# A change to a kernel

A Trainium2 kernel in raw Bass. Each change is traced through the code before it is run; then its result is given, and at the end why.

## The reference

~~~python
import numpy as np
import jax
import jax.numpy as jnp
def _softmax(x, axis=-1):
    return jax.nn.softmax(x, axis=axis)
def _gelu(x):
    return jax.nn.gelu(x, approximate=True)
def _silu(x):
    return jax.nn.silu(x)
def _sigmoid(x):
    return jax.nn.sigmoid(x)
def _layernorm(x, axis=-1, eps=1e-05):
    m = jnp.mean(x, axis=axis, keepdims=True)
    v = jnp.var(x, axis=axis, keepdims=True)
    return (x - m) / jnp.sqrt(v + eps)
def _scatter_add(tgt, idx, src, axis=0):
    return tgt.at[idx].add(src)
def _segment_sum(src, seg, n):
    return jax.ops.segment_sum(src, seg, n)
kernel_name = 'mk_adj_ffn_d1_adj_r2_af7ca8'
def setup_inputs(seed: int=0):
    np.random.seed(seed)
    _w = jnp.asarray
    def _rec_inputs():
        import jax
        import jax.numpy as jnp
        _gk = jax.random.key(seed)
        x = 7.22e-05 + 1 * jax.random.normal(jax.random.fold_in(_gk, 1), (16, 512, 128), jnp.float32)
        _w = (1.0 + jnp.arange(512, dtype=jnp.float32)) ** (-0.5)
        _w = _w / _w.mean()
        _pij = jnp.clip(0.00390625 * _w[:, None] * _w[None, :], 0.0, 1.0)
        _a = jax.random.uniform(jax.random.fold_in(_gk, 2), (16, 512, 512)) < _pij
        adj = _a.astype(jnp.int32)
        return (x, adj)
    x, adj = _rec_inputs()
    def _L0_gnn_setup():
        import jax, jax.numpy as jnp
        import numpy as np
        B, N, IN_F, OUT_F = (32, 512, 128, 128)
        ALPHA = 0.2
        NEG_INF = -9000000000000000.0
        key = jax.random.key(seed)
        k1, k2, k3, k4 = jax.random.split(key, 4)
        h = jax.random.normal(k1, (B, N, IN_F), dtype=jnp.float32)
        adj = jax.random.randint(k2, (B, N, N), 0, 2, dtype=jnp.int32)
        W = jax.random.normal(k3, (OUT_F, IN_F), dtype=jnp.float32) * 0.05
        a = jax.random.normal(k4, (1, 2 * OUT_F), dtype=jnp.float32) * 0.05
        return {'h': h, 'adj': adj, 'W': W, 'a': a}
    _L0_gnn_all = _L0_gnn_setup()
    _L0_gnn_in = {k: v for k, v in _L0_gnn_all.items() if k in ('W', 'a')}
    del _L0_gnn_all
    def _L0_ffn_setup():
        import math
        import jax, jax.numpy as jnp
        import numpy as np
        CAPACITY_FACTOR = 1.25
        TOP_K = 2
        LN_EPS = 1e-05
        def _layer_norm(x, gamma, beta):
            mu = jnp.mean(x, axis=-1, keepdims=True)
            var = jnp.var(x, axis=-1, keepdims=True)
            return (x - mu) * jax.lax.rsqrt(var + LN_EPS) * gamma + beta
        key = jax.random.key(seed)
        ks = jax.random.split(key, 4)
        B, S, D, F, E = (8, 2048, 128, 256, 8)
        x = jax.random.normal(ks[0], (B, S, D), dtype=jnp.float32)
        Wr = jax.random.normal(ks[1], (D, E), dtype=jnp.float32) / np.sqrt(D)
        br = jnp.zeros((E,), jnp.float32)
        W1 = jax.random.normal(ks[2], (E, D, F), dtype=jnp.float32) / np.sqrt(D)
        b1 = jnp.zeros((E, F), jnp.float32)
        W2 = jax.random.normal(ks[3], (E, F, D), dtype=jnp.float32) / np.sqrt(F)
        b2 = jnp.zeros((E, D), jnp.float32)
        gamma = jnp.ones((D,), jnp.float32)
        beta = jnp.zeros((D,), jnp.float32)
        return {'x': x, 'Wr': Wr, 'br': br, 'W1': W1, 'b1': b1, 'W2': W2, 'b2': b2, 'gamma': gamma, 'beta': beta}
    _L0_ffn_all = _L0_ffn_setup()
    _L0_ffn_in = {k: v for k, v in _L0_ffn_all.items() if k in ('Wr', 'br', 'W1', 'b1', 'W2', 'b2', 'gamma', 'beta')}
    del _L0_ffn_all
    return {'x': x, 'adj': adj, 'L0_gnn_W': _L0_gnn_in['W'], 'L0_gnn_a': _L0_gnn_in['a'], 'L0_ffn_Wr': _L0_ffn_in['Wr'], 'L0_ffn_br': _L0_ffn_in['br'], 'L0_ffn_W1': _L0_ffn_in['W1'], 'L0_ffn_b1': _L0_ffn_in['b1'], 'L0_ffn_W2': _L0_ffn_in['W2'], 'L0_ffn_b2': _L0_ffn_in['b2'], 'L0_ffn_gamma': _L0_ffn_in['gamma'], 'L0_ffn_beta': _L0_ffn_in['beta']}
def reference(x, adj, L0_gnn_W, L0_gnn_a, L0_ffn_Wr, L0_ffn_br, L0_ffn_W1, L0_ffn_b1, L0_ffn_W2, L0_ffn_b2, L0_ffn_gamma, L0_ffn_beta):
    import jax
    import jax.numpy as jnp
    def _L0_gnn_ref(h, adj, W, a):
        import jax, jax.numpy as jnp
        import numpy as np
        B, N, IN_F, OUT_F = (32, 512, 128, 128)
        ALPHA = 0.2
        NEG_INF = -9000000000000000.0
        Wh = jnp.einsum('bni,oi->bno', h, W)
        a1 = a[0, :OUT_F]
        a2 = a[0, OUT_F:]
        si = Wh @ a1
        sj = Wh @ a2
        e = jax.nn.leaky_relu(si[:, :, None] + sj[:, None, :], negative_slope=ALPHA)
        attention = jnp.where(adj > 0, e, NEG_INF)
        attention = jax.nn.softmax(attention, axis=-1)
        h_prime = jnp.einsum('bij,bjo->bio', attention, Wh)
        return jax.nn.elu(h_prime)
    def _L0_ffn_ref(x, Wr, br, W1, b1, W2, b2, gamma, beta):
        import math
        import jax, jax.numpy as jnp
        import numpy as np
        CAPACITY_FACTOR = 1.25
        TOP_K = 2
        LN_EPS = 1e-05
        def _layer_norm(x, gamma, beta):
            mu = jnp.mean(x, axis=-1, keepdims=True)
            var = jnp.var(x, axis=-1, keepdims=True)
            return (x - mu) * jax.lax.rsqrt(var + LN_EPS) * gamma + beta
        B, S, D = x.shape
        E = Wr.shape[1]
        N = B * S
        K = TOP_K
        logits = jnp.mean(x, axis=1) @ Wr + br
        routing_weights = jax.nn.softmax(logits, axis=-1)
        capacity = float(math.ceil(N * CAPACITY_FACTOR / E))
        expected_loads = routing_weights.sum(axis=0) * (N / B)
        scale = jnp.where(expected_loads > capacity, capacity / expected_loads, 1.0)
        routing_weights = jax.nn.softmax(routing_weights * scale, axis=-1)
        rw_tok = jnp.broadcast_to(routing_weights[:, None, :], (B, S, E)).reshape(N, E)
        top_w, top_i = jax.lax.top_k(rw_tok, K)
        top_w = jax.nn.softmax(top_w, axis=-1)
        xf = x.reshape(N, D)
        h = jax.nn.gelu(jnp.einsum('nd,edf->enf', xf, W1) + b1[:, None, :], approximate=False)
        y = jnp.einsum('enf,efd->end', h, W2) + b2[:, None, :]
        w_dense = jnp.zeros((N, E), x.dtype).at[jnp.arange(N)[:, None], top_i].add(top_w)
        out = jnp.einsum('ne,end->nd', w_dense, y).reshape(B, S, D)
        out = _layer_norm(out + x, gamma, beta)
        return out
    x = x + _L0_gnn_ref(_layernorm(x, axis=-1), adj, L0_gnn_W, L0_gnn_a)
    x = x + _L0_ffn_ref(_layernorm(x, axis=-1), L0_ffn_Wr, L0_ffn_br, L0_ffn_W1, L0_ffn_b1, L0_ffn_W2, L0_ffn_b2, L0_ffn_gamma, L0_ffn_beta)
    return x
_drawn_inputs = setup_inputs
def setup_inputs(seed=0):
    import zlib
    import numpy as np
    out = dict(_drawn_inputs(seed))
    spreads = {'L0_ffn_br': (0.0, 0.1),
     'L0_ffn_b1': (0.0, 0.381),
     'L0_ffn_b2': (0.0, 0.28),
     'L0_ffn_gamma': (1.0, 0.2),
     'L0_ffn_beta': (0.0, 0.1)}
    factors = {}
    for name, (base, spread) in spreads.items():
        noise = np.random.default_rng([zlib.crc32(name.encode()), seed]).standard_normal(out[name].shape)
        drawn = base * np.exp(spread * noise) if base else spread * noise
        out[name] = jnp.asarray(drawn.astype(out[name].dtype))
    for name, factor in factors.items():
        out[name] = (out[name] * factor).astype(out[name].dtype)
    return out
~~~

## The kernel

This version passes the check below. Parts that the changes do not touch are left out, as marked.

~~~python
from contextlib import ExitStack
import concourse.bass as bass
from concourse import mybir
F32 = mybir.dt.float32
F32R = mybir.dt.float32r
BF16 = mybir.dt.bfloat16
I32 = mybir.dt.int32
U32 = mybir.dt.uint32
ALU = mybir.AluOpType
ACT = mybir.ActivationFunctionType
AX_X = mybir.AxisListType.X
P = 128
# ... lines 13 to 16 left out
TOP_K = 2
def gat_moe_kernel(nc, x, adj, gnn_w, gnn_a, w_router, b_router, w1, b1, w2, b2, gamma, beta, out):
    B, N, D = x.shape
    E, _, F = w1.shape
    T = N // P
    FC = F // P
    KC = TOP_K * FC
    WHX = D + 3
    BANK = 512
    assert D == P and N == BANK and T * T == 16 and B % 2 == 0 and B >= 8 and KC == 4
    capacity = float(-(-int(B * N * CAPACITY_FACTOR) // E))
# ... lines 28 to 30 left out
    with ExitStack() as ctx:
        def sb(name, shape, dt=F32):
            return ctx.enter_context(nc.sbuf_tensor(name, shape, dt))
        def psum(name, shape, dt=F32):
            return ctx.enter_context(nc.psum_tensor(name, shape, dt))
        def sem(name):
            return ctx.enter_context(nc.semaphore(name))
# ... lines 38 to 43 left out
        idle_in = sb("idle_in", [P, N], BF16)
# ... lines 45 to 82 left out
        wr_sb = sb("wr_sb", [P, E])
        br_sb = sb("br_sb", [B, E])
        b1_sb = sb("b1_sb", [E, F])
        b2_sb = sb("b2_sb", [E, D])
        expert_iota = sb("expert_iota", [B, E])
        r_logit = sb("r_logit", [B, E])
        r_scaled = sb("r_scaled", [B, E])
        r_exp = sb("r_exp", [B, E])
        r_weight = sb("r_weight", [B, E])
        r_scale = sb("r_scale", [B, E])
# ... lines 93 to 98 left out
        onehot = sb("onehot", [B, TOP_K, E])
        w_diag = sb("w_diag", [B, B, TOP_K])
        onehot_t = sb("onehot_t", [E, B, TOP_K])
        w_dense_t = sb("w_dense_t", [E, B])
        top_exp = sb("top_exp", [B, 2])
        r_neg = sb("r_neg", [B, 1])
        gate_bc = sb("gate_bc", [P, B * TOP_K])
        b1_sel = sb("b1_sel", [P, FC, B * TOP_K])
        b2_rows = sb("b2_rows", [B, D])
        b2_spread = nc.dram_tensor("b2_spread", [B, D], F32, kind="Internal")
        w1_parts = sb("w1_parts", [P, E, 2, F], F32R)
        w2r = [sb(f"w2r{i}", [P, TOP_K, FC, D]) for i in range(2)]
        w2s = [sb(f"w2s{i}", [P, TOP_K, FC, D]) for i in range(2)]
# ... lines 112 to 117 left out
            h_exp = early("h_exp", [P, T * D])
            x1_part = early("x1_part", [P, T * D])
# ... lines 120 to 126 stand in the diff
                 for buf in (logit, prob_t) for q in range(T)]
        zs, zn, out_sb, zg = spare[0:2], spare[2:4], spare[4:6], spare[6]
# ... lines 129 to 132 left out
        lt_ps = [banks[:, 4, :], banks[:, 5, :]]
# ... lines 134 to 177 left out
        s_x2t_ps = sem("x2_transposed")
        s_x2t = sem("x2t_ready")
        s_rps = sem("router_psum")
        s_rdve = sem("router_vector")
        s_ract = sem("router_scalar")
# ... lines 183 to 189 stand in the diff
        s_x2e = sem("x2_last_tiles")
        s_x2f = sem("x2_before_last_ready")
# ... lines 192 to 198 stand in the diff
        s_hid_ps = sem("hidden_in_psum")
        s_hid = sem("hidden_ready")
# ... lines 201 to 216 left out
        s_store = [sem("out_stored0"), sem("out_stored1")]
        router_steps = {}
# ... lines 219 to 226 stand in the diff
            def load_x(b):
                if b >= 4:
                    sp.wait_ge(s_x[b % 4], 16 * (b // 4))
                sp.dma_start(x_all[:, b, :].rearrange("p (t d) -> p t d", t=T), x_dram[b]).then_inc(s_x[b % 4], 16)
            def load_small():
                sp.dma_start(beta_less_one[:], beta.rearrange("(a d) -> a d", a=1).to_broadcast([P, D])).then_inc(s_gb, 16)
                sp.dma_start(gamma_bc[:], gamma.rearrange("(a d) -> a d", a=1).to_broadcast([P, D])).then_inc(s_gb, 16)
                sp.dma_start(wr_sb[:], w_router).then_inc(s_rw, 16)
                sp.dma_start(br_sb[:], b_router.rearrange("(a e) -> a e", a=1).to_broadcast([B, E])).then_inc(s_rw, 16)
                sp.dma_start(b1_sb[:], b1).then_inc(s_rw, 16)
                sp.dma_start(b2_sb[:], b2).then_inc(s_rw, 16)
            sp.dma_start(gnn_w_sb[:], gnn_w).then_inc(s_gw, 16)
            sp.dma_start(a_src[:], gnn_a[0:1, 0:D].rearrange("a d -> d a")).then_inc(s_gw, 16)
            sp.dma_start(a_dst[:], gnn_a[0:1, D:2 * D].rearrange("a d -> d a")).then_inc(s_gw, 16)
            load_x(0)
            load_x(1)
            sp.wait_ge(s_adj[0], 16)
            load_x(2)
            load_x(3)
            for b in range(4, B):
                sp.wait_ge(s_mask, b - 3)
                load_x(b)
                if b == 5:
                    sp.dma_start(w1_parts[:, :, 1, :].bitcast(F32), w1.rearrange("e p f -> p e f")).then_inc(s_w1raw, 16)
# ... lines 251 to 262 stand in the diff
                    sp.wait_ge(s_w2, TOP_K * (b - 1))
                for k in range(TOP_K):
# ... lines 265 to 280 stand in the diff
                    sp.wait_ge(s_o, b + 1)
                    sp.dma_start(out_dram[b], out_sb[par].rearrange("p (t d) -> p t d", t=T)).then_inc(s_store[par], 16)
            sp.wait_ge(s_o, B - 1)
            sp.dma_start(out_dram[END], out_sb[0].rearrange("p (t d) -> p t d", t=T)).then_inc(s_store[0], 16)
            for t in range(T):
                sp.wait_ge(s_o_last, t + 1)
                sp.dma_start(out_dram[B - 1, :, t, :], out_sb[1][:, t * D:(t + 1) * D]).then_inc(s_out_last, 16)
            sp.wait_ge(s_out_last, 16 * T)
            sp.wait_ge(s_store[0], 16 * (B // 2))
            sp.wait_ge(s_store[1], 16 * (B // 2 - 1))
        @block.gpsimd
        def _(pool):
# ... lines 293 to 297 left out
            nc.gpsimd.iota(expert_iota[:], pattern=[[1, E]], base=0, channel_multiplier=0,
# ... lines 299 to 304 left out
            def norms(b):
                first, second = b < B, 0 <= b - NORM_LAG <= END
                kinds = slice(0 if first else 1, 2 if second else 1)
# ... lines 308 to 333 left out
            def scale_x2(b):
# ... lines 335 to 337 left out
                pool.wait_ge(s_n2, 2 * b + 2)
                for t in range(T):
# ... lines 340 to 350 stand in the diff
                nc.gpsimd.tensor_scalar(veps2[:, pair], mv2[:, pair, 1], LN_EPS, 1.0, ALU.add, ALU.mult).then_inc(s_n2e, 1)
                pool.wait_ge(s_n2e, 1 + 2 * i)
                nc.gpsimd.tensor_tensor(rstd2[:, pair], veps2[:, pair], minus_half[:, pair], ALU.pow).then_inc(s_n2e, 1)
            def step(n):
                if 0 <= n + 3 <= END + NORM_LAG:
                    norms(n + 3)
                if 0 <= n - 2 <= END:
# ... lines 358 to 364 left out
            load_adj(2)
            norms(2)
# ... lines 367 to 374 stand in the diff
            pool.wait_ge(s_gb, 32)
            nc.gpsimd.tensor_scalar(beta_less_one[:], beta_less_one[:], -1.0, 1.0, ALU.add, ALU.mult).then_inc(s_const, 1)
            pool.wait_ge(s_const, 4)
            pool.wait_ge(s_idx, 1)
            e = pool.value_load(top_idx[0:1, 1:2], min_val=0, max_val=E - 1)
            pool.wait_ge(s_w1lo, 4)
            nc.gpsimd.tensor_copy(w1_pair[0][:, 1], w1_parts[:, e]).then_inc(s_pick[1], 1)
# ... lines 382 to 390 stand in the diff
                if b >= 1:
                    pool.wait_ge(s_pch3, base)
# ... lines 393 to 399 left out
                pool.wait_ge(s_pch3, base + 3)
                nc.gpsimd.tensor_tensor(nb3[par][:], nm3[:], rstd3[par][:], ALU.mult).then_inc(s_pch3, 1)
# ... lines 402 to 407 stand in the diff
            pool.wait_ge(s_pch3, 4 * (B - 1))
            pool.wait_ge(s_zn, T * (b - 1))
# ... lines 410 to 417 left out
        def _(dve):
            nc.vector.memset(idle_in[:], 1.0).then_inc(s_dconst, 1)
# ... lines 420 to 427 left out
            nc.vector.tensor_scalar(gnn_w_centred[:], gnn_w_sb[:], w_mean[:, 0:1], None, ALU.subtract).then_inc(s_centre, 1)
            def stats1(b):
                dve.wait_ge(s_x[b % 4], 16 * (b // 4) + 16)
                if b >= 2:
                    dve.wait_ge(s_norm, 2 * (b - 1))
                for t in range(0, T, 2):
                    nc.vector.bn_stats(bn12[b % 2][:, 0, t:t + 2, :].rearrange("p t k -> p (t k)"),
                                       x_all[:, b, t * D:(t + 2) * D].rearrange("p (t d) -> p d t", t=2)).then_inc(s_bn1, 1)
            def make_mask(b):
                dve.wait_ge(s_adj[b % 2], 16 * (b // 2) + 16)
                nc.vector.tensor_scalar(mask[:], adj_sb[b % 2][:], 0.0, -MASKED, ALU.is_le, ALU.mult).then_inc(s_mask, 1)
            def masked_max(b, t):
                if t == 0:
                    dve.wait_ge(s_mask, b + 1)
                    dve.wait_ge(s_dst, b + 1)
                nc.vector.tensor_tensor_reduce(out=masked_dst[b % 2][:, t, :], in0=mask[:, t, :], in1=dst_ps, scale=1.0,
                                               scalar=-3e38, op0=ALU.add, op1=ALU.max,
                                               accum_out=dst_max[:, t:t + 1]).then_inc(s_md, 1)
            def shift_max(b):
                dve.wait_ge(s_md, T * b + T)
                nc.vector.tensor_tensor(z_max[:], whx[b % 3][:, :, 1], dst_max[:], ALU.add).then_inc(s_shift, 1)
            def shift_row(b):
                dve.wait_ge(s_shift, 4 * b + 1)
                nc.vector.scalar_tensor_tensor(out=row_max[:], in0=z_max[:], scalar=ALPHA, in1=z_max[:], op0=ALU.mult,
                                               op1=ALU.max).then_inc(s_shift, 1)
            def shift_low(b):
                dve.wait_ge(s_shift, 4 * b + 2)
                if b >= 1:
                    dve.wait_ge(s_leaky, T * b)
                nc.vector.scalar_tensor_tensor(out=shift_neg[:], in0=whx[b % 3][:, :, 1], scalar=ALPHA, in1=row_max[:],
                                               op0=ALU.mult, op1=ALU.subtract).then_inc(s_shift, 1)
            def shift_high(b):
                dve.wait_ge(s_shift, 4 * b + 2)
                nc.vector.tensor_tensor(shift_pos[b % 2][:], whx[b % 3][:, :, 1], row_max[:], ALU.subtract).then_inc(s_shift, 1)
            def logits(b, t):
                if t == 0:
                    dve.wait_ge(s_shift, 4 * b + 4)
                dve.wait_ge(s_leaky, T * b + t + 1)
                if b >= 1:
                    dve.wait_ge(s_lt, T * (b - 1) + t + 1)
                nc.vector.scalar_tensor_tensor(out=logit[:, t, :], in0=masked_dst[b % 2][:, t, :],
                                               scalar=shift_pos[b % 2][:, t:t + 1], in1=leaky[:, t, :],
                                               op0=ALU.add, op1=ALU.max).then_inc(s_logit, 1)
            def invert_sums(b):
                if b >= 1:
                    dve.wait_ge(s_hatt, T * b)
                dve.wait_ge(s_av, T * b + T)
                nc.vector.reciprocal(inv_sum[:], av_ps[:, :, D]).then_inc(s_inv, 1)
            def residual_pos(b):
                dve.wait_ge(s_hatt, T * b + T)
                nc.vector.scalar_tensor_tensor(out=x1_part[:], in0=h_att[:].rearrange("p t d -> p (t d)"), scalar=0.0,
                                               in1=x_all[:, b, :], op0=ALU.max, op1=ALU.add).then_inc(s_x1p, 1)
            def residual_neg(b):
                dve.wait_ge(s_hexp, b + 1)
                dve.wait_ge(s_x1p, b + 1)
                nc.vector.scalar_tensor_tensor(out=x1_all[:, b, :], in0=h_exp[:], scalar=1.0, in1=x1_part[:],
                                               op0=ALU.min, op1=ALU.add).then_inc(s_x1, 1)
            def stats2(b):
                dve.wait_ge(s_x1, b + 1)
                if b >= 2:
                    dve.wait_ge(s_n2, 2 * (b - 1))
                for t in range(0, T, 2):
                    nc.vector.bn_stats(bn12[(b + NORM_LAG) % 2][:, 1, t:t + 2, :].rearrange("p t k -> p (t k)"),
                                       x1_all[:, b, t * D:(t + 2) * D].rearrange("p (t d) -> p d t", t=2)).then_inc(s_bn2, 1)
            def scale_x2_last(t):
                tile = slice(t * D, (t + 1) * D)
# ... lines 494 to 499 stand in the diff
                if 0 <= n + 4 <= B - 1:
                    stats1(n + 4)
                if 0 <= n <= B - 1:
                    shift_low(n)
                if 0 <= n - 2 <= END:
                    stats2(n - 2)
                if 0 <= n <= B - 1:
                    shift_high(n)
                if 0 <= n + 1 <= B - 1:
                    masked_max(n + 1, 0)
                if 0 <= n <= B - 1:
                    logits(n, 0)
                if 0 <= n <= B - 1:
                    logits(n, 1)
                if 0 <= n - 1 <= END:
                    invert_sums(n - 1)
                if 0 <= n + 1 <= B - 1:
                    masked_max(n + 1, 1)
                if 0 <= n <= B - 1:
                    logits(n, 2)
                if 0 <= n + 1 <= B - 1:
                    masked_max(n + 1, 2)
                if 0 <= n <= B - 1:
                    logits(n, 3)
                if 0 <= n + 1 <= B - 1:
                    masked_max(n + 1, 3)
                if 0 <= n - 1 <= END:
                    residual_pos(n - 1)
                if 0 <= n + 1 <= B - 1:
                    shift_max(n + 1)
                if 0 <= n + 2 <= B - 1:
                    make_mask(n + 2)
                if 0 <= n + 1 <= B - 1:
                    shift_row(n + 1)
            stats1(0)
            stats1(1)
            make_mask(0)
            for t in range(T):
                masked_max(0, t)
            shift_max(0)
# ... lines 540 to 551 stand in the diff
            masked_max(1, 2)
# ... lines 553 to 562 stand in the diff
                    dve.wait_ge(s_hid_ps, KC * (b - 1))
                dve.wait_ge(s_hi, b + 1)
                nc.vector.tensor_tensor(x2t_lo[par][:], x2t_all[:, b, :], x2t_hi[par][:].bitcast(F32),
                                        ALU.subtract).then_inc(s_x2lo, 1)
# ... lines 567 to 572 left out
            def residual_pos_tile(t):
                b, tile = B - 1, slice(t * D, (t + 1) * D)
# ... lines 575 to 577 left out
            def residual_neg_tile(t):
                b, tile = B - 1, slice(t * D, (t + 1) * D)
# ... lines 580 to 583 left out
            def stats_tile(t):
                b, tile = B - 1, slice(t * D, (t + 1) * D)
# ... lines 586 to 591 left out
            residual_neg(END)
            stats2(END)
# ... lines 594 to 608 left out
            aggregate_tile(2)
            residual_neg_tile(3)
            stats_tile(3)
# ... lines 612 to 617 stand in the diff
                ins.then_inc(s_rdve, 1)
                dve.wait_ge(s_rdve, rc[0])
# ... lines 620 to 630 left out
            link(nc.vector.scalar_tensor_tensor(out=r_logit[:], in0=r_ps[0:B, 0:E], scalar=1.0 / N, in1=br_sb[:],
# ... lines 632 to 635 left out
            split_x2t_lo(0)
            dve.wait_ge(s_ract, 1)
# ... lines 638 to 643 stand in the diff
            link(nc.vector.tensor_tensor(r_scaled[:], r_weight[:], r_scale[:], ALU.mult))
            link(nc.vector.max(top_val[:], r_scaled[:]))
# ... lines 646 to 650 left out
            for k in range(TOP_K):
# ... lines 652 to 656 left out
            link(nc.vector.tensor_scalar(top_w[:, 0:1], top_exp[:, 1:2], 1.0, r_s2[:, 3:4], ALU.subtract, ALU.mult))
            router_steps["difference"] = rc[0]
            dve.wait_ge(s_rps, 4)
            link(nc.vector.tensor_copy(onehot_t[:], r_ps[0:E, 0:TOP_K * B].rearrange("e (k b) -> e b k", k=TOP_K)))
# ... lines 661 to 665 left out
            for k in range(TOP_K):
# ... lines 667 to 669 left out
            link(nc.vector.tensor_copy(b1_sel[:], r2_ps[:, 64:64 + FC * B * TOP_K].rearrange("p (c n) -> p c n", c=FC)))
            router_steps["selected"] = rc[0]
            dve.wait_ge(s_rps, 6)
            link(nc.vector.tensor_copy(gate_bc[:], r_ps[:, 64:64 + B * TOP_K]))
            router_steps["spread"] = rc[0]
            link(nc.vector.tensor_tensor(onehot_t[:], onehot_t[:],
                                         gate_bc[0:E].rearrange("e (b k) -> e b k", k=TOP_K), ALU.mult))
            link(nc.vector.tensor_tensor(w_dense_t[:], onehot_t[:, :, 0], onehot_t[:, :, 1], ALU.add))
            router_steps["dense"] = rc[0]
            dve.wait_ge(s_rps, 7)
# ... lines 680 to 687 stand in the diff
            def add_beta(b):
                par = b % 2
# ... lines 690 to 713 left out
            def scale_gamma(b):
                par = b % 2
                dve.wait_ge(s_zn, T * b + T)
                if b >= 1:
                    dve.wait_ge(s_o, b)
                nc.vector.tensor_tensor(zg.rearrange("p (t d) -> p t d", t=T), zn[par].rearrange("p (t d) -> p t d", t=T),
                                        gamma_bc[:].unsqueeze(1).to_broadcast([P, T, D]), ALU.mult).then_inc(s_zg, 1)
            def finish(b):
                par = b % 2
                if b >= 2:
                    dve.wait_ge(s_store[par], 16 * (b // 2))
                dve.wait_ge(s_zg, b + 1)
                dve.wait_ge(s_x1b, b + 1)
                nc.vector.tensor_tensor(out_sb[par], zg, x1_all[:, b, :], ALU.add).then_inc(s_o, 1)
            dve.wait_ge(s_gb, 32)
            dve.wait_ge(s_x2, T * END)
# ... lines 730 to 734 left out
            dve.wait_ge(s_b2mix[0], 16)
            dve.wait_ge(s_x2t_ps, B)
            add_b2(0)
            add_b2(1)
            def step2(n):
# ... lines 740 to 751 left out
                if 0 <= n - 1 <= END - 1:
                    scale_gamma(n - 1)
                if 0 <= n - 1 <= END - 1:
                    finish(n - 1)
            for n in range(B - 2):
                step2(n)
            def gamma_tile(t):
                par, tile = 1, slice(t * D, (t + 1) * D)
                nc.vector.scalar_tensor_tensor(out=zn[par][:, tile], in0=last_y_ps[t], scalar=mv3[par][:, t, 0:1],
                                               in1=gamma_bc[:], op0=ALU.subtract, op1=ALU.mult).then_inc(s_zg_last, 1)
            def out_tile(t):
                b, par, tile = B - 1, 1, slice(t * D, (t + 1) * D)
# ... lines 764 to 771 left out
            def last_stats(t):
                b, par = B - 1, (B - 1) % 2
                if t == 0:
                    dve.wait_ge(s_mv3, T * (B - 1))
                    dve.wait_ge(s_pch3, 4 * (b - 1))
                dve.wait_ge(s_y_last, t + 1)
# ... lines 778 to 791 stand in the diff
            gamma_tile(1)
            finish(END)
            last_stats(2)
# ... lines 795 to 797 left out
            last_stats(3)
# ... lines 799 to 804 left out
        def _(act):
            def copy_xnt(b):
                act.wait_ge(s_xt_ps, b + 1)
                if b >= 1:
                    act.wait_ge(s_wh_ps, b)
                nc.scalar.copy(xnt[:], tr_ps).then_inc(s_xt, 1)
            def copy_wh(b):
                act.wait_ge(s_wh_ps, b + 1)
                if b < 3:
                    act.wait_ge(s_dconst, 5)
                else:
                    act.wait_ge(s_av, T * (b - 2))
                    act.wait_ge(s_shift, 4 * (b - 2))
                act.wait_ge(s_norm, 2 * b + 2)
                for t in range(T):
                    nc.scalar.activation(whx[b % 3][:, t, 0:D + 2], wh_ps[:, t, 0:D + 2], ACT.Copy,
                                         scale=rstd12[b % 4][:, 0, t:t + 1]).then_inc(s_wh, 1)
            def leaky_part(b, t):
                if t == 0:
                    act.wait_ge(s_shift, 4 * b + 3)
                if b >= 1:
                    act.wait_ge(s_logit, T * (b - 1) + t + 1)
                nc.scalar.activation(leaky[:, t, :], masked_dst[b % 2][:, t, :], ACT.Identity,
                                     bias=shift_neg[:, t:t + 1], scale=ALPHA).then_inc(s_leaky, 1)
# ... lines 829 to 852 left out
            def probs(b, t):
                act.wait_ge(s_lt, T * b + t + 1)
                if b >= 1:
                    act.wait_ge(s_av, T * (b - 1) + t + 1)
                nc.scalar.activation(prob_t[:, t, :], lt_ps[t % 2], ACT.Exp).then_inc(s_prob, 1)
            def copy_x2t(b):
                act.wait_ge(s_x2t_ps, b + 1)
                nc.scalar.activation(x2t_all[:, b, :], tr_ps, ACT.Copy, accum_out=x2_sum[:, b:b + 1]).then_inc(s_x2t, 1)
            def scale_x2_before_last():
                b, c = END, END + NORM_LAG
                act.wait_ge(s_x1, b + 1)
                act.wait_ge(s_n2, 2 * b + 2)
                for t in range(T):
                    tile = slice(t * D, (t + 1) * D)
                    nc.scalar.activation(x_all[:, b, tile], x1_all[:, b, tile], ACT.Identity, bias=nb2[c % 2][:, t:t + 1],
                                         scale=rstd12[c % 4][:, 1, t:t + 1]).then_inc(s_x2f, 1)
            def split_w1_hi(part):
                es = slice(part * E // 4, (part + 1) * E // 4)
                act.wait_ge(s_w1raw, 16)
                nc.scalar.copy(w1_parts[:, es, 0, :], w1_parts[:, es, 1, :].bitcast(F32)).then_inc(s_w1hi, 1)
            def step(n):
                if 0 <= n - 1 <= END:
                    normalize(n - 1)
                if 0 <= n <= B - 1:
                    probs(n, 1)
                if 0 <= n - 1 <= END:
                    exp_h(n - 1)
                if 0 <= n + 2 <= B - 1:
                    copy_wh(n + 2)
                if 0 <= n <= B - 1:
                    probs(n, 2)
                if 0 <= n <= B - 1:
                    probs(n, 3)
                if 0 <= n + 1 <= B - 1:
                    leaky_part(n + 1, 0)
                if 0 <= n + 1 <= B - 1:
                    leaky_part(n + 1, 1)
                if 0 <= n - 2 <= END:
                    copy_x2t(n - 2)
                if 0 <= n + 1 <= B - 1:
                    leaky_part(n + 1, 2)
                if 0 <= n + 1 <= B - 1:
                    leaky_part(n + 1, 3)
                if 0 <= n + 3 <= B - 1:
                    copy_xnt(n + 3)
                if 0 <= n + 1 <= B - 1:
                    probs(n + 1, 0)
            def split_hi(b):
                par = b % 2
                if b >= 2:
                    act.wait_ge(s_hid_ps, KC * (b - 1))
                nc.scalar.copy(x2t_hi[par][:], x2t_all[:, b, :]).then_inc(s_hi, 1)
            copy_xnt(0)
            act.wait_ge(s_prep_ps, 1)
            nc.scalar.copy(wh_weights[:], dst_ps[:, 0:D + 2]).then_inc(s_prep, 1)
            copy_wh(0)
            copy_xnt(1)
            copy_wh(1)
            for t in range(T):
# ... lines 912 to 918 stand in the diff
            normalize(B - 2)
            probs(B - 1, 1)
            exp_h(B - 2)
            probs(B - 1, 2)
# ... lines 923 to 931 stand in the diff
            split_hi(0)
            split_hi(1)
# ... lines 934 to 936 left out
            act.wait_ge(s_x2t_ps, B)
            nc.scalar.copy(x2t_all[:, B - 1, :], tr_ps).then_inc(s_x2t, 1)
            act.wait_ge(s_idx, 1)
            e = act.value_load(top_idx[0:1, 0:1], min_val=0, max_val=E - 1)
            act.wait_ge(s_w1lo, 4)
            nc.scalar.copy(w1_pair[0][:, 0], w1_parts[:, e]).then_inc(s_pick[0], 1)
# ... lines 943 to 945 left out
            nc.scalar.activation(top_exp[:], top_val[:, 0:TOP_K], ACT.Exp, bias=r_neg[:]).then_inc(s_ract, 1)
# ... lines 947 to 950 left out
            def norm_z(b):
# ... lines 952 to 955 left out
                for t in range(T):
                    tile = slice(t * D, (t + 1) * D)
                    nc.scalar.activation(zn[par][:, tile], zs[par][:, tile], ACT.Identity, bias=nb3[par][:, t:t + 1],
                                         scale=rstd3[par][:, t:t + 1]).then_inc(s_zn, 1)
            def apply_gelu(b):
                par = b % 2
                if b >= 2:
                    act.wait_ge(s_y, b - 1)
                for kc in range(KC):
                    k, c = kc // FC, kc % FC
                    act.wait_ge(s_hid_ps, KC * b + kc + 1)
                    nc.scalar.activation(hidden[par][:, kc, :], hid_ps[kc], ACT.Gelu,
                                         bias=b1_sel[:, c, b * TOP_K + k:b * TOP_K + k + 1]).then_inc(s_hid, 1)
            def scale_w2(b):
# ... lines 970 to 973 left out
                for k in range(TOP_K):
                    nc.scalar.activation(w2s[par][:, k], w2r[par][:, k], ACT.Copy,
                                         scale=gate_bc[:, b * TOP_K + k:b * TOP_K + k + 1]).then_inc(s_w2, 1)
            act.wait_ge(s_rdve, router_steps["selected"])
            apply_gelu(0)
# ... lines 979 to 981 left out
            def step2(n):
                if 0 <= n + 1 <= B - 1:
                    apply_gelu(n + 1)
# ... lines 985 to 987 left out
                    scale_w2(n + 1)
                if 0 <= n - 1 <= END - 1:
# ... lines 990 to 998 stand in the diff
            def keep_busy(times):
                for _ in range(times):
                    nc.tensor.matmul(lt_ps[0], idle_in[:, 0:P], idle_in[:], start=True, stop=True)
            def transpose_x(b):
                if b >= 5:
                    pe.wait_ge(s_x2t, b - 4)
                if b >= 1:
                    pe.wait_ge(s_xt, b)
# ... lines 1007 to 1010 left out
            def project(b):
                pe.wait_ge(s_xt, b + 1)
                if b >= 1:
                    pe.wait_ge(s_wh, T * b)
                for t in range(T):
                    last = nc.tensor.matmul(wh_ps[:, t, 0:D + 2], xnt[:, t * P:(t + 1) * P], wh_weights[:],
                                            start=True, stop=True)
                last.then_inc(s_wh_ps, 1)
# ... lines 1019 to 1026 left out
            def transpose_x2(b):
                if b == B - 1:
                    pe.wait_ge(s_x2e, T)
                elif b == END:
# ... lines 1031 to 1038 left out
                last.then_inc(s_x2t_ps, 1)
            def transpose_logits(b, t):
# ... lines 1041 to 1043 left out
                for c in range(T):
                    last = nc.tensor.transpose(lt_ps[t % 2][:, c * P:(c + 1) * P], logit[:, t, c * P:(c + 1) * P],
# ... lines 1046 to 1060 left out
            def step(n):
                if 0 <= n - 3 <= END:
# ... lines 1063 to 1071 left out
                if 0 <= n + 2 <= B - 1:
                    project(n + 2)
# ... lines 1074 to 1086 left out
            keep_busy(8)
# ... lines 1088 to 1096 left out
            project(0)
            keep_busy(5)
            spread_dst(0)
            transpose_x(1)
            keep_busy(2)
            project(1)
# ... lines 1103 to 1112 stand in the diff
            attend(0, 1)
            spread_dst(2)
            attend(0, 2)
# ... lines 1116 to 1127 left out
            def stay_warm(times):
                for _ in range(times):
                    nc.tensor.matmul(lt_ps[0], mask[:, 0, 0:P], mask[:, 1, :], start=True, stop=True)
            transpose_x2(B - 3)
            stay_warm(WARM[0])
            transpose_x2(B - 2)
            stay_warm(WARM[1])
# ... lines 1135 to 1143 left out
            nc.tensor.matmul(r_ps[0:B, 0:E], x2_sum[:], wr_sb[:], start=True, stop=True).then_inc(s_rps, 1)
            transpose_x2(B - 1)
            stay_warm(WARM[2])
            pe.wait_ge(s_rdve, router_steps["weighted"])
            nc.tensor.matmul(r2_ps[0:B, 0:E], ones[0:B, 0:B], r_weight[:], start=True, stop=True).then_inc(s_rps, 1)
            stay_warm(WARM[3])
            pe.wait_ge(s_rdve, router_steps["onehot"])
            for k in range(TOP_K):
                last = nc.tensor.transpose(r_ps[0:E, 16 * k:16 * k + B], onehot[:, k, :], ident[0:B, 0:B])
            last.then_inc(s_rps, 1)
            def select_b1():
                pe.wait_ge(s_rdve, router_steps["transposed"])
                oh = onehot_t[:].rearrange("e b k -> e (b k)")
                for c in range(FC):
                    last = nc.tensor.matmul(r2_ps[:, 64 + c * B * TOP_K:64 + (c + 1) * B * TOP_K],
                                            b1_sb[:, c * P:(c + 1) * P], oh, start=True, stop=True)
                last.then_inc(s_rps, 1)
            def spread_gates():
                pe.wait_ge(s_rdve, router_steps["gated"])
                nc.tensor.matmul(r_ps[:, 64:64 + B * TOP_K], ones[0:B, :], w_diag[:].rearrange("b c k -> b (c k)"),
# ... lines 1164 to 1166 left out
                nc.tensor.matmul(r2_ps[0:B, 128:128 + D], w_dense_t[:], b2_sb[:], start=True, stop=True).then_inc(s_rps, 1)
            def hidden_part(b, between=(None,) * KC):
# ... lines 1169 to 1175 stand in the diff
                    if first and c == 0:
                        pe.wait_ge(s_pick[k], 1)
# ... lines 1178 to 1184 stand in the diff
                                     stop=True).then_inc(s_hid_ps, 1)
                    if between[kc] is not None:
                        between[kc]()
            def out_part(b):
                par = b % 2
                pe.wait_ge(s_hid, KC * b + KC)
                pe.wait_ge(s_w2, TOP_K * b + TOP_K)
                if b >= 2:
                    pe.wait_ge(s_z, b - 1)
                for t in range(T):
                    for kc in range(KC):
                        last = nc.tensor.matmul(y_ps[par][:, t * D:(t + 1) * D], hidden[par][:, kc, t * P:(t + 1) * P],
                                                w2s[par][:, kc // FC, kc % FC, :], start=(kc == 0), stop=(kc == KC - 1))
# ... lines 1198 to 1200 left out
            def last_out_part():
# ... lines 1202 to 1207 left out
                pe.wait_ge(s_hid, KC * b + 1)
                last_residual(3)
                pe.wait_ge(s_w2, TOP_K * b + TOP_K)
                pe.wait_ge(s_hid, KC * b + KC)
                for t in range(T):
                    for kc in range(KC):
                        last = nc.tensor.matmul(last_y_ps[t], hidden[par][:, kc, t * P:(t + 1) * P],
                                                w2s[par][:, kc // FC, kc % FC, :], start=False, stop=(kc == KC - 1))
                    last.then_inc(s_y_last, 1)
            pe.wait_ge(s_x2t, B)
            hidden_part(0, (select_b1, spread_gates, mix_b2, None))
            def step2(n):
                if 0 <= n + 1 <= B - 1:
                    hidden_part(n + 1)
                if 0 <= n <= B - 1:
# ... lines 1223 to 1230 stand in the diff
_OUTS = [((16, 512, 128), 'float32')]
def kernel(**inputs):
# ... lines 1233 to 1242 left out
    for i, (shape, dtype) in enumerate(_OUTS):
# ... lines 1244 to 1248 left out
~~~

## The check

Each version is built for the chip and then run in the instruction-level simulator with its race detector on. The run must end, and the outputs must be finite and agree with the reference within bounds. A version can fail by a data race, a semaphore race, a deadlock, NaN or inf, wrong values, a read of memory that it has not written, or a refusal by the build. The simulator fills memory that was never written with NaN and refuses most reads of bytes that still belong to an earlier tile.

## Change 1, to the kernel above

~~~diff
--- before.py
+++ after.py
@@ -120,7 +120,7 @@
         b2_mix = sb("b2_mix", [P, B, D])
         x2t_hi = [sb(f"x2t_hi{i}", [P, N], F32R) for i in range(2)]
         x2t_lo = [sb(f"x2t_lo{i}", [P, N], F32R) for i in range(2)]
-        w1_pair = [sb(f"w1_pair{i}", [P, TOP_K, 2, F], F32R) for i in range(2)]
+        w1_pair = [sb(f"w1_pair{i}", [P, TOP_K, 2, F], F32R) for i in range(3)]
         masked_dst = [masked_even, masked_odd]
         hidden = [masked_even, leaky]
         spare = [buf[:].rearrange("p t (u n) -> p (t u) n", u=N // P)[:, q * T:(q + 1) * T, :].rearrange("p t d -> p (t d)")
@@ -183,7 +183,7 @@
         s_idx = sem("top_idx_ready")
         s_b2_row = sem("b2_rows_ready")
         s_b2_out = sem("b2_rows_spread")
-        s_b2mix = [sem("b2_mix_loaded0"), sem("b2_mix_loaded1")]
+        s_b2mix = [sem(f"b2_mix_loaded{i}") for i in range(3)]
         s_n2e = sem("norm2_end_chain")
         s_pick = [sem("first_w1_copied0"), sem("first_w1_copied1")]
         s_x1b = sem("x1b_ready")
@@ -192,7 +192,7 @@
         s_w1raw = sem("w1_raw_loaded")
         s_w1hi = sem("w1_high_parts_ready")
         s_w1lo = sem("w1_low_parts_ready")
-        s_w1 = [sem("w1_loaded0"), sem("w1_loaded1")]
+        s_w1 = [sem(f"w1_loaded{i}") for i in range(3)]
         s_w2r = [sem("w2_loaded0"), sem("w2_loaded1")]
         s_hi = sem("x2t_high_part_ready")
         s_x2lo = sem("x2t_low_part_ready")
@@ -219,8 +219,8 @@
         END = B - 2
         NORM_LAG = 5
         PAIRS = T // 2
-        WARM = (6, 2, 2, 7)
-        B2_FIRST = 4
+        WARM = (11, 3, 2, 7)
+        B2_PARTS = (0, 2, 5, B)
         block = ctx.enter_context(nc.Block())
         @block.sync
         def _(sp):
@@ -251,12 +251,11 @@
                 if b == 7:
                     load_small()
             def load_w1(b):
-                par = b % 2
-                if b >= 2:
-                    sp.wait_ge(s_hid_ps, KC * (b - 1))
+                if b >= 3:
+                    sp.wait_ge(s_hid_ps, KC * (b - 2))
                 for k in range(TOP_K):
                     e = sp.value_load(top_idx[b:b + 1, k:k + 1], min_val=0, max_val=E - 1)
-                    sp.dma_start(w1_pair[par][:, k].bitcast(F32), w1_parts[:, e].bitcast(F32)).then_inc(s_w1[par], 16)
+                    sp.dma_start(w1_pair[b % 3][:, k].bitcast(F32), w1_parts[:, e].bitcast(F32)).then_inc(s_w1[b % 3], 16)
             def load_w2(b):
                 par = b % 2
                 if b >= 2:
@@ -265,16 +264,15 @@
                     e = sp.value_load(top_idx[b:b + 1, k:k + 1], min_val=0, max_val=E - 1)
                     sp.dma_start(w2r[par][:, k, :, :], w2[e].rearrange("(c p) d -> p c d", p=P)).then_inc(s_w2r[par], 16)
             sp.wait_ge(s_w1lo, 4)
-            sp.wait_ge(s_x2t_ps, B)
             sp.wait_ge(s_idx, 1)
             load_w1(1)
             load_w2(0)
+            load_w1(2)
             load_w2(1)
-            load_w1(2)
-            load_w2(2)
             for n in range(B):
-                if 1 <= n < B - 2:
-                    load_w1(n + 2)
+                if n + 3 < B:
+                    load_w1(n + 3)
+                if n + 2 < B:
                     load_w2(n + 2)
                 if n >= 2:
                     b, par = n - 2, n % 2
@@ -340,11 +338,6 @@
                     tile = slice(t * D, (t + 1) * D)
                     nc.gpsimd.tensor_scalar(x_all[:, b, tile], x1_all[:, b, tile], rstd12[c % 4][:, 1, t:t + 1],
                                             nb2[c % 2][:, t:t + 1], ALU.mult, ALU.add).then_inc(s_x2, 1)
-            def split_w1_lo(part):
-                es = slice(part * E // 4, (part + 1) * E // 4)
-                pool.wait_ge(s_w1hi, part + 1)
-                nc.gpsimd.tensor_tensor(w1_parts[:, es, 1, :], w1_parts[:, es, 1, :].bitcast(F32),
-                                        w1_parts[:, es, 0, :].bitcast(F32), ALU.subtract).then_inc(s_w1lo, 1)
             def norm2_last_pair(i):
                 pair = slice(2 * i, 2 * i + 2)
                 pool.wait_ge(s_mv2, 2 * i + 2)
@@ -367,8 +360,6 @@
             load_adj(3)
             for n in range(B):
                 step(n)
-                if 5 <= n < 9:
-                    split_w1_lo(n - 5)
             norms(END + NORM_LAG)
             for i in range(PAIRS):
                 norm2_last_pair(i)
@@ -382,9 +373,12 @@
             pool.wait_ge(s_b2_row, 1)
             nc.gpsimd.dma_start(b2_spread[:, :], b2_rows[:]).then_inc(s_b2_out, 16)
             pool.wait_ge(s_b2_out, 16)
-            for i, part in enumerate((slice(0, B2_FIRST), slice(B2_FIRST, B))):
+            def load_b2(i):
+                part = slice(B2_PARTS[i], B2_PARTS[i + 1])
                 nc.gpsimd.dma_start(b2_mix[:, part, :], b2_spread[part, :].rearrange("(a b) d -> a b d", a=1).to_broadcast(
                     [P, part.stop - part.start, D])).then_inc(s_b2mix[i], 16)
+            load_b2(0)
+            load_b2(1)
             def norm3(b):
                 par = b % 2
                 base = 4 * b
@@ -402,6 +396,8 @@
             def step2(n):
                 if 0 <= n <= B - 1:
                     norm3(n)
+                if n == 0:
+                    load_b2(2)
             for n in range(B - 1):
                 step2(n)
             b, par = B - 1, (B - 1) % 2
@@ -494,6 +490,11 @@
                 dve.wait_ge(s_n2e, 2 + 2 * (t // 2))
                 nc.vector.tensor_scalar(x_all[:, B - 1, tile], x1_all[:, B - 1, tile], mv2[:, t, 0:1], rstd2[:, t:t + 1],
                                         ALU.subtract, ALU.mult).then_inc(s_x2e, 1)
+            def split_w1_lo(part):
+                es = slice(part * E // 4, (part + 1) * E // 4)
+                dve.wait_ge(s_w1hi, part + 1)
+                nc.vector.tensor_tensor(w1_parts[:, es, 1, :], w1_parts[:, es, 1, :].bitcast(F32),
+                                        w1_parts[:, es, 0, :].bitcast(F32), ALU.subtract).then_inc(s_w1lo, 1)
             def step(n):
                 if 0 <= n - 2 <= END:
                     residual_neg(n - 2)
@@ -540,12 +541,10 @@
             shift_row(0)
             shift_low(0)
             shift_high(0)
+            stats1(2)
             make_mask(1)
-            stats1(2)
-            stats1(3)
-            stats1(4)
+            logits(0, 0)
             masked_max(1, 0)
-            logits(0, 0)
             logits(0, 1)
             masked_max(1, 1)
             logits(0, 2)
@@ -553,10 +552,39 @@
             logits(0, 3)
             masked_max(1, 3)
             shift_max(1)
+            stats1(3)
+            shift_row(1)
+            shift_low(1)
+            shift_high(1)
             make_mask(2)
-            shift_row(1)
-            for n in range(1, B):
+            stats1(4)
+            stats1(5)
+            masked_max(2, 0)
+            logits(1, 0)
+            logits(1, 1)
+            invert_sums(0)
+            masked_max(2, 1)
+            logits(1, 2)
+            masked_max(2, 2)
+            logits(1, 3)
+            masked_max(2, 3)
+            residual_pos(0)
+            shift_max(2)
+            make_mask(3)
+            shift_row(2)
+            for n in range(2, B - 1):
                 step(n)
+            residual_neg(END - 1)
+            shift_low(B - 1)
+            stats2(END - 1)
+            shift_high(B - 1)
+            logits(B - 1, 0)
+            logits(B - 1, 1)
+            invert_sums(END)
+            logits(B - 1, 2)
+            logits(B - 1, 3)
+            split_w1_lo(0)
+            residual_pos(END)
             def split_x2t_lo(b):
                 par = b % 2
                 if b >= 2:
@@ -612,6 +640,8 @@
             aggregate_tile(3)
             for t in range(T):
                 scale_x2_last(t)
+            split_w1_lo(1)
+            split_w1_lo(2)
             rc = [0]
             def link(ins):
                 rc[0] += 1
@@ -638,6 +668,7 @@
             link(nc.vector.reciprocal(r_s1[:, 3:4], r_s1[:, 2:3]))
             link(nc.vector.tensor_scalar(r_weight[:], r_exp[:], r_s1[:, 3:4], None, ALU.mult))
             router_steps["weighted"] = rc[0]
+            split_w1_lo(3)
             dve.wait_ge(s_rps, 3)
             link(nc.vector.reciprocal(r_scale[:], r2_ps[0:B, 0:E]))
             link(nc.vector.tensor_scalar(r_scale[:], r_scale[:], capacity / N, 1.0, ALU.mult, ALU.min))
@@ -680,8 +711,8 @@
             nc.vector.tensor_copy(b2_rows[:], r2_ps[0:B, 128:128 + D]).then_inc(s_b2_row, 1)
             def add_b2(b):
                 par = b % 2
-                if b == B2_FIRST:
-                    dve.wait_ge(s_b2mix[1], 16)
+                if b in B2_PARTS[1:3]:
+                    dve.wait_ge(s_b2mix[B2_PARTS.index(b)], 16)
                 nc.vector.tensor_tensor(x_all[:, b, :].rearrange("p (t d) -> p t d", t=T),
                                         x_all[:, b, :].rearrange("p (t d) -> p t d", t=T),
                                         b2_mix[:, b, :].unsqueeze(1).to_broadcast([P, T, D]), ALU.add).then_inc(s_x2b, 1)
@@ -778,14 +809,14 @@
                 nc.vector.bn_stats(bn3[:, t, :], last_y_ps[t]).then_inc(s_bn3_last, 1)
                 dve.wait_ge(s_bn3_last, t + 1)
                 nc.vector.bn_aggr(mv3[par][:, t, :], bn3[:, t, :]).then_inc(s_mv3_last, 1)
+            scale_gamma(END - 1)
+            finish(END - 1)
             sum_z(END)
             stats3(END)
             aggregate3(END)
-            scale_gamma(END - 1)
-            finish(END - 1)
             last_stats(0)
+            last_stats(1)
             scale_gamma(END)
-            last_stats(1)
             dve.wait_ge(s_zg, END)
             dve.wait_ge(s_mv3_last, 2)
             gamma_tile(0)
@@ -912,7 +943,15 @@
                 leaky_part(0, t)
             copy_xnt(2)
             probs(0, 0)
-            for n in range(B - 1):
+            copy_wh(2)
+            probs(0, 1)
+            probs(0, 2)
+            probs(0, 3)
+            for t in range(T):
+                leaky_part(1, t)
+            copy_xnt(3)
+            probs(1, 0)
+            for n in range(1, B - 1):
                 step(n)
                 if 4 <= n < 8:
                     split_w1_hi(n - 4)
@@ -923,9 +962,9 @@
             probs(B - 1, 3)
             last_normalize(0)
             last_normalize(1)
-            copy_x2t(B - 3)
             last_normalize(2)
             last_normalize(3)
+            copy_x2t(B - 3)
             scale_x2_before_last()
             copy_x2t(B - 2)
             act.wait_ge(s_logit, T * B)
@@ -990,9 +1029,9 @@
                     norm_z(n - 1)
             for n in range(B - 2):
                 step2(n)
+            apply_gelu(B - 1)
             scale_w2(B - 1)
             norm_z(END - 1)
-            apply_gelu(B - 1)
             norm_z(END)
         @block.tensor
         def _(pe):
@@ -1103,10 +1142,11 @@
             keep_busy(5)
             spread_dst(1)
             transpose_x(2)
-            keep_busy(8)
+            keep_busy(5)
             transpose_logits(0, 0)
+            keep_busy(3)
+            project(2)
             transpose_logits(0, 1)
-            project(2)
             transpose_logits(0, 2)
             attend(0, 0)
             transpose_logits(0, 3)
@@ -1169,7 +1209,7 @@
                 par = b % 2
                 first = b == 0
                 if not first:
-                    pe.wait_ge(s_w1[par], 32 * (b // 2) + 32 * par)
+                    pe.wait_ge(s_w1[b % 3], 32 * (b // 3) + (32 if b % 3 else 0))
                 pe.wait_ge(s_x2lo, b + 1)
                 for kc in range(KC):
                     k, c = kc // FC, kc % FC
@@ -1178,7 +1218,7 @@
                     if b >= 1:
                         pe.wait_ge(s_hid, KC * (b - 1) + kc + 1)
                     columns = slice(c * P, (c + 1) * P)
-                    hi, lo = w1_pair[par][:, k, 0, columns], w1_pair[par][:, k, 1, columns]
+                    hi, lo = w1_pair[b % 3][:, k, 0, columns], w1_pair[b % 3][:, k, 1, columns]
                     nc.tensor.matmul(hid_ps[kc], lo, x2t_hi[par][:], start=True, stop=False)
                     nc.tensor.matmul(hid_ps[kc], hi, x2t_lo[par][:], start=False, stop=False)
                     nc.tensor.matmul(hid_ps[kc], hi, x2t_hi[par][:], start=False,
@@ -1223,8 +1263,8 @@
                     out_part(n)
             for n in range(B - 2):
                 step2(n)
+            hidden_part(B - 1)
             out_part(B - 2)
-            hidden_part(B - 1)
             last_out_part()
 _INS = ['x', 'adj', 'L0_gnn_W', 'L0_gnn_a', 'L0_ffn_Wr', 'L0_ffn_br', 'L0_ffn_W1', 'L0_ffn_b1', 'L0_ffn_W2', 'L0_ffn_b2',
         'L0_ffn_gamma', 'L0_ffn_beta']
~~~

### Trace

1. Hunks, in order.
   - `w1_pair` goes from 2 to 3 buffers; `s_b2mix` and `s_w1` go from 2 to 3 semaphores.
   - `WARM` is retuned and `B2_FIRST` becomes `B2_PARTS = (0, 2, 5, B)`.
   - SP: `load_w1` indexes by `b % 3` and waits three batches back. `wait_ge(s_x2t_ps, B)` goes. The load order changes.
   - Pool: `split_w1_lo` leaves; `load_b2` comes in three parts, the third inside `step2(0)`.
   - DVE: `split_w1_lo` arrives in four places; prologue, `n = 1` and `n = B - 1` are unrolled; `add_b2` waits are changed; the tail is reordered.
   - ACT: step 0 is unrolled with `copy_wh(2)` earlier; `copy_x2t(B - 3)` and `apply_gelu(B - 1)` move.
   - PE: `keep_busy(8)` becomes 5 before and 3 after `transpose_logits(0, 0)`; `project(2)` moves ahead of `transpose_logits(0, 1)`; three-way `w1_pair` reads; `hidden_part(B - 1)` goes ahead of `out_part(B - 2)`.

2. Space. One more `w1_pair` is 2·2·256·4 = 4096 B per partition. Many allocations, and the ones that `early(...)` may share, are left out, so no total can be formed. This stays a small residual risk.

3. Do the `s_w1` counts still match? Batch 0 comes from `s_pick`. PE waits for `32 * (b // 3) + (32 if b % 3 else 0)`. b=1: `s_w1[1]` at 32, after two DMAs. b=2: `s_w1[2]` at 32. b=3: `s_w1[0]` at 32, the first two DMAs on it. b=4: 64. b=15: `s_w1[0]` at 160, from batches 3, 6, 9, 12, 15. All are full totals. Reuse: `load_w1(3)` waits for `s_hid_ps` 4, the end of `hidden_part(0)`, the last reader of `w1_pair[0]`. `load_w1(15)` waits for 52 = 4·13, the end of batch 12. Those waits also put the earlier increments of the same semaphore behind. The counts hold.

4. Does the removed `s_x2t_ps` wait leave `w1_pair` or `w2r` unguarded? SP still waits for `s_w1lo` 4 and `s_idx` 1. `s_idx` comes from the router, which needs `x2_sum` and DVE work placed after `residual_neg_tile(3)` and `stats_tile(3)`. The printed early users `h_exp` and `x1_part` are finished by then. The exact sharing is left out; nothing printed is left open.

5. `split_w1_lo` on DVE waits for `s_w1hi` at `part + 1`; ACT produces those in steps 4 to 7. Part 0 sits after `logits(B - 1, 3)`, parts 1 and 2 after `scale_x2_last`, part 3 after "weighted". Readers on ACT, Pool and SP wait for `s_w1lo` 4, and all four increments now come from one engine in order. It does not touch `rc`, so router counts stay. The operands are SBUF tensors with equal starts. Clean.

6. b2 parts. `add_b2(0)` waits for `s_b2mix[0]`; batch 2 is index 1, batch 5 is index 2. Part 2 is issued after `norm3(0)`, which needs only batch 0 sums, and DVE needs it first at batch 5. No cycle, and each semaphore carries one DMA.

7. DVE prologue. `stats1(5)` needs `s_norm` 8, from `norms(3)` in Pool `step(0)`, behind `load_adj(3)`; `make_mask(1)` and `make_mask(2)` now precede that request. `masked_max(1, 0)` follows `make_mask(1)` and waits for `s_mask` 2. `make_mask(2)` follows `shift_max(1)`, whose `s_md` wait covers the reads of `mask`. `shift_low(1)` waits for `s_leaky` 4, which ACT produces for batch 0 without needing batch 1's shifts. No cycle in printed lines.

8. ACT and PE around batch 0. ACT runs `probs(0, 0)`, `copy_wh(2)`, `probs(0, 1)`. PE runs `transpose_logits(0, 0)`, `keep_busy(3)`, `project(2)`, `transpose_logits(0, 1)`. `project(2)` waits for `s_xt` 3 and `s_wh` 8, both met by ACT copies issued earlier. `copy_wh(2)` waits for `s_wh_ps` 3, now available before `transpose_logits(0, 1)`. No hang.

9. What does the relocated `keep_busy(3)` write? Its body is `nc.tensor.matmul(lt_ps[0], idle_in[:, 0:P], idle_in[:], start=True, stop=True)`, a full 512-column write of bank 4. `transpose_logits(0, 0)` just before writes `lt_ps[t % 2]`, with t = 0: the same `lt_ps[0]`, `banks[:, 4, :]`.
   The reader is `probs(0, 0)`: `act.wait_ge(s_lt, T * b + t + 1)`, so `s_lt` 1, then an Exp of `lt_ps[0]` into `prob_t[:, 0, :]`.
   Is there anything that keeps the three matmuls behind that Exp? `keep_busy` has no wait. The next printed call after it is `project(2)`, whose waits come too late. A wait on `s_prob` before `transpose_logits(0, 2)` would also come after them. Nor is the Exp ordered before them by the producer: it starts only once the transposes have completed.
   So the PE write and the ACT read of bank 4, all quadrants, are unordered. Before the change the eight dummies preceded the transposes and PE order covered them. The Trainium skill's PSUM page says a TensorE write and a ScalarE read of one bank and quadrant at once raise a collision, and that the reader gets wrong data.

10. What would the values be if the dummies land first? `idle_in` is all ones, so each element is 128, and Exp(128) overflows fp32 to inf. Wrong data follows the same fault; the unordered access is met as soon as the detector sees the pair.

11. Remaining places. The later `stay_warm` calls also target `lt_ps[0]`; their positions are unchanged, only counts. The PE tail: `hidden_part(B - 1)` waits for `s_hid` up to 60, from `apply_gelu(14)` in ACT `step2(13)`. `apply_gelu(15)` waits for `s_y` 14, from `out_part(13)`. No cycle. The DVE tail: `scale_gamma(END - 1)` waits for `norm_z(13)`, which ACT reaches after `apply_gelu(15)`; that needs no later DVE output in the printed lines.

12. Weighing. Rotation, splits and reordering close. The `keep_busy(3)` write over `lt_ps[0]` before `probs(0, 0)` is unordered on every schedule and comes very early, in batch 0. Overflow to inf is its consequence and ranks second; a space refusal is only a guess. The forecast is a data race on PSUM bank 4.

Verdict before the run: it fails with a data race (chance of passing: 3 in 100).

### Result

The version produced NaN or inf.

~~~text
NonfiniteError: dt.float32@banks_set+2048:[[4096, 128], [1, 512]]_acted has 65536 nonfinite elements, 100%
~~~

## Trying a fix

Steps 9 and 10 found this fault. `banks_set+2048` with 128 × 512 elements is all of bank 4, `lt_ps[0]`; its 65536 nonfinite results match `probs(0, 0)` taking Exp of the 128s written by `keep_busy(3)`. The dummies must precede `transpose_logits(0, 0)`.

~~~diff
--- before.py
+++ after.py
@@ -1143,7 +1143,6 @@
             spread_dst(1)
             transpose_x(2)
-            keep_busy(5)
+            keep_busy(8)
             transpose_logits(0, 0)
-            keep_busy(3)
             project(2)
             transpose_logits(0, 1)
~~~

All eight dummies now come before the transposes, which overwrite bank 4, and nothing writes `lt_ps[0]` between `transpose_logits(0, 0)` and `project(2)`. `project(2)` keeps its earlier place. No count or space total changes. The remaining risk is a fault that the early inf hid: the left-out buffer sharing behind the removed `s_x2t_ps` wait, or the reordered prologue and tails. The printed waits there close, so a pass is likely. Chance of passing: 85 in 100.

The patched version passed the check.

The run confirms that with all eight dummies ahead of the transposes the values are right and no second fault appears, in the check and not on a chip. The patch cures the fault. It gives up the split of 5 and 3. "The dummies must precede" is too strong: `pe.wait_ge(s_prob, 1)` ahead of `keep_busy(3)` would also order them, at the cost of PE waiting for the Exp. No run tested another hunk alone.

## Why change 1 failed

The rule comes from the code: a PSUM bank may be overwritten only after the reader of its last result has finished, and `keep_busy` has no wait of its own. Before the change queue order on PE put every dummy ahead of the transposes, and `s_lt` put the Exp behind those.

A chip would be harmed: the dummies destroy unread logits, and the PSUM page adds a bank collision with wrong data if they overlap the read. Not run there.

The trace in hindsight. Step 9 found the cause, and step 10 had the exact value: "each element is 128, and Exp(128) overflows fp32 to inf". Step 12 went wrong by ranking the effects: "Overflow to inf is its consequence and ranks second". It assumed that the detector would report the unordered pair before the bad value was seen.

The printed order spoke for NaN or inf. Three dummies follow the transposes at once with no wait, while ACT must first receive `s_lt`. Overwriting before the read was the natural schedule. Why no race was reported first is not shown by the message.

The space residue of steps 2 and 12 is settled: the patched version keeps the third `w1_pair` and passes.

To carry over. When warm-up matmuls move behind a producer, check that their scratch bank holds no unread result. Then compute what the reader's function makes of the dummy value, because an overflow there may be reported instead of the race.
